# A change to a kernel

A Trainium2 kernel in raw Bass. Each change is traced through the code before it is run; then its result is given, and at the end why.

## The inputs

From the reference program:

~~~python
kernel_name = 'mk_decoder_preln_d1_seqx_r4_fb8ff1'
~~~

The reference program's inputs, by name, type and shape:

~~~text
x: float32 [64, 128, 256]
ctx_1024: float32 [64, 128, 256]
mask_BxSxS2_ik1: int32 [64, 128, 128]
L0_attn_w_q: float32 [256, 256]
L0_attn_w_k: float32 [256, 64]
L0_attn_w_v: float32 [256, 64]
L0_attn_w_o: float32 [256, 256]
L0_attn_g: float32 [256]
L0_xattn_Wq: float32 [1024, 256]
L0_xattn_bq: float32 [1024]
L0_xattn_Wk: float32 [1024, 256]
L0_xattn_bk: float32 [1024]
L0_xattn_Wv: float32 [1024, 256]
L0_xattn_bv: float32 [1024]
L0_xattn_Wo: float32 [256, 1024]
L0_xattn_bo: float32 [256]
L0_ffn_weight: float32 [256, 256]
L0_ffn_bias: float32 [256]
~~~

## The kernel

This version passes the check below. Parts that the changes do not touch are left out, as marked.

~~~python
from contextlib import ExitStack
import numpy as np
import concourse.bass as bass
from concourse import mybir
F32 = mybir.dt.float32
F32R = mybir.dt.float32r
BF16 = mybir.dt.bfloat16
I32 = mybir.dt.int32
ALU = mybir.AluOpType
ACT = mybir.ActivationFunctionType
AX_X = mybir.AxisListType.X
P = 128
B, S, D = 64, 128, 256
KC = D // P
PAIR = 2
UNITS = B // PAIR
HEADS, KV, DH = 16, 4, 16
DX = 1024
XC = DX // P
GROUPS = 4
W = PAIR * D
# ... lines 22 to 33 left out
MAGIC = 1.5 * 2.0 ** 20
# ... lines 35 to 46 stand in the diff
    def back(self, k):
        return Step(self.n - k, self.mod - k)
    def live(self):
        return not isinstance(self.n, int) or 0 <= self.n < UNITS
def at_least(eng, sem, n):
    if not isinstance(n, int) or n > 0:
        eng.wait_ge(sem, n)
# ... lines 54 to 65 left out
def decoder_layer(nc, x_d, ctx_d, mask_d, wq_d, wk_d, wv_d, wo_d, g_d, Wq_d, bq_d, Wk_d, bk_d,
                  Wv_d, bv_d, Wo_d, bo_d, fw_d, fb_d, const_d, out_d):
    with ExitStack() as stack:
        def sb(name, shape, dt=F32):
            return stack.enter_context(nc.sbuf_tensor(name, [P] + shape, dt))
        def sem(name):
            return stack.enter_context(nc.semaphore(name))
        const = sb("const", [C_END])
        ident = const[:, C_ID:C_ID + P]
        rope_q = const[:, C_RQ:C_RQ + P]
        rope_k = const[:, C_RK:C_RK + 2 * P].rearrange("p (v n) -> p v n", v=2)
        ident_bf = sb("ident_bf", [P], BF16)
# ... lines 78 to 88 stand in the diff
        u_0 = sb("u_0", [1])
# ... lines 90 to 96 stand in the diff
        x = sb("x", [4, PAIR, D])
# ... lines 98 to 100 left out
        stats = sb("stats", [3, PAIR, 6])
# ... lines 102 to 111 stand in the diff
        kS = sb("kS", [2, 2, 2, PAIR, P], F32R)
        V = sb("V", [2, PAIR, KV, 2 * DH])
        top = sb("top", [PAIR, GROUPS, 2, 2])
        topN = sb("topN", [PAIR, 2, P], BF16)
        topT = sb("topT", [PAIR, 2, P], BF16)
# ... lines 117 to 124 stand in the diff
        e_bias = sb("e_bias", [2, PAIR])
        a = sb("a", [2, PAIR, P])
# ... lines 127 to 133 stand in the diff
        inv_scale = sb("inv_scale", [PAIR * NB])
# ... lines 135 to 143 stand in the diff
        Wk = place_a[:, XC * D:].rearrange("p (j n) -> p j n", **chunks)
        Wv = place_b[:, 0:XC * D].rearrange("p (j n) -> p j n", **chunks)
        Wo = place_b[:, XC * D:].rearrange("p (j n) -> p j n", j=KC)
# ... lines 147 to 153 stand in the diff
        x1, x1b, xn2, xn3 = (place_c[:, k * 2 * W:(k + 1) * 2 * W]
                             .rearrange("p (r b n) -> p r b n", r=2, b=PAIR) for k in range(4))
# ... lines 156 to 162 stand in the diff
        y_out = [sem(f"y_out{r}") for r in range(2)]
        stacked = [sem(f"stacked{r}") for r in range(2)]
        attn_in, Wo_in, score_in, value_in, rest_in = (
# ... lines 166 to 171 stand in the diff
        rstd_done = [sem(f"rstd_done{i}") for i in range(3)]
        xn_done = [sem(f"xn_done{i}") for i in range(3)]
        v_done = sem("v_done")
        high_done = [sem("q_high_done"), sem("k_high_done")]
        low_done = [sem("q_low_done"), sem("k_low_done")]
        s1_done = [sem(f"s1_done{b}") for b in range(PAIR)]
        max_done = [sem(f"max_done{b}") for b in range(PAIR)]
        hi_done = [sem(f"hi_done{b}") for b in range(PAIR)]
        top_done = [sem(f"top_done{b}") for b in range(PAIR)]
        s2_done = [sem(f"s2_done{b}") for b in range(PAIR)]
# ... lines 182 to 188 stand in the diff
        quant = sem("quant")
        quo_done, rnd_done = sem("quo_done"), sem("rnd_done")
        xd_done = sem("xd_done")
        set_pool, set_dve = sem("set_pool"), sem("set_dve")
        set_pe, set_act = sem("set_pe"), sem("set_act")
        x_u = x_d.rearrange("(u b) s d -> u s b d", b=PAIR)
        ctx_u = ctx_d.rearrange("(u b) s d -> u s b d", b=PAIR)
# ... lines 196 to 205 stand in the diff
                return w.rearrange("(c p) n -> p c n", c=c)
            def row_everywhere(v):
                return v.rearrange("(a n) -> a n", a=1).broadcast_to([P, D])
            def load_x(t):
                at_least(sp, out["wo"], t.n - 3)
                sp.dma_start(x[:, t.mod, :, :], x_u[t.n]).then_inc(x_in[t.mod], 16)
            load_x(Step(0, 0))
            sp.dma_start(const[:], const_d).then_inc(attn_in, 16)
# ... lines 214 to 221 stand in the diff
                sp.dma_start(b_cols[:, n, :], b_d.rearrange("(p j) -> p j", j=XC)).then_inc(score_in, 16)
            for w, w_d, arrived in ((Wq, Wq_d, score_in), (Wk, Wk_d, score_in), (Wv, Wv_d, value_in)):
                sp.dma_start(w[:], w_d.rearrange("(p j) n -> p j n", j=XC)).then_inc(arrived, 16)
            sp.dma_start(y_bias[:], row_everywhere(bo_d)).then_inc(rest_in, 16)
            sp.dma_start(f_bias[:], row_everywhere(fb_d)).then_inc(rest_in, 16)
            sp.dma_start(fw[:], rows(fw_d, KC)).then_inc(rest_in, 16)
            sp.dma_start(wo[:], rows(wo_d, KC)).then_inc(rest_in, 16)
# ... lines 229 to 268 left out
        def _(pe):
            mm, tr = nc.tensor.matmul, nc.tensor.transpose
            def score_side():
# ... lines 272 to 278 left out
                pe.wait_ge(set_act, 1)
                for c in range(KC):
                    for j in range(XC):
# ... lines 282 to 288 stand in the diff
                              start=(j == 0), stop=(j == XC - 1))
                for j in range(XC):
                    last = mm(ps_s[:, 1, D:D + 1], b_wide[:, 0, j, :], b_cols[:, 0, j:j + 1],
                              start=(j == 0), stop=(j == XC - 1))
                for c in range(KC):
                    for j in range(XC):
                        last = mm(ps_s[:, 1, D + 1 + c:D + 2 + c], Wk[:, j, c * P:(c + 1) * P],
# ... lines 296 to 302 stand in the diff
                for c in range(KC):
                    for j in range(XC):
                        last = mm(ps_f[:, 1, c * D:(c + 1) * D], Wv[:, j, c * P:(c + 1) * P],
                                  WoT[:, j, :], start=(j == 0), stop=(j == XC - 1))
                last.then_inc(set_pe, 1)
                for j in range(XC):
                    last = mm(ps_f[:, 3, 0:D], b_wide[:, 1, j, :], WoT[:, j, :],
# ... lines 310 to 334 stand in the diff
                v = t.back(lag)
                if not v.live():
                    return
                at_least(pe, ready, count(v))
                bank_free(t, name)
                for c in range(KC):
                    for b in range(PAIR):
                        k = c * PAIR + b
                        last = tr(bank(name)[:, k * P:(k + 1) * P], src(v, b, c), ident)
                last.then_inc(done[name], 1)
            def products(t, lag, name, lhsT, w, waits):
                v = t.back(lag)
                if not v.live():
                    return
                for sm in waits:
                    at_least(pe, sm, v.n + 1)
                bank_free(t, name)
                for b in range(PAIR):
                    for c in range(KC):
# ... lines 354 to 359 stand in the diff
                    return
                r = v.mod % 2
                if b == 0:
                    pe.wait_ge(stacked[r], STACK * (v.n - r) + 2 * STACK)
# ... lines 364 to 373 left out
            def transpose_max(t, b):
                v = t.back(2)
                if not v.live():
                    return
                name = f"mT{b}"
                pe.wait_ge(top_done[b], v.n + 1)
                bank_free(t, name)
                to = bank(name)[:, 0:P].bitcast(BF16)
                for ch in range(2):
                    last = tr(to[:, ch * P:(ch + 1) * P], topN[:, b, ch, :], ident_bf[:])
                last.then_inc(done[name], 1)
            def scores(t, b):
# ... lines 386 to 390 left out
                for g in range(GROUPS):
                    for h in range(2):
                        to = ps_s[:, g, h * 256:(h + 1) * 256]
# ... lines 394 to 396 left out
            def weighted_values(t, b):
                v = t.back(2)
                if not v.live():
                    return
# ... lines 401 to 407 stand in the diff
                    last = mm(bank(name)[32 * kv:32 * kv + 32, :], V[:, v.mod % 2, b, kv, :], pr,
                              start=True, stop=True)
                last.then_inc(done[name], 1)
            def transpose_out(t, b):
# ... lines 412 to 417 left out
                for k in range(4):
                    last = tr(bank(name)[:, k * P:(k + 1) * P], O[:, b, k * P:(k + 1) * P], ident)
                last.then_inc(done[name], 1)
            def step(t):
# ... lines 422 to 457 stand in the diff
                    pe.wait_ge(out["ot0"], t.n - 2)
                transposes(t, 3, "snT", lambda v, b, c: s[:, b, c * P:(c + 1) * P],
                           out["ot1"], lambda v: v.n + 1)
                v = t.back(4)
                if v.live():
                    pe.wait_ge(out["G"], v.n + 1)
                    bank_free(t, "e")
                    for b in range(PAIR):
                        for c in range(KC):
# ... lines 467 to 479 stand in the diff
                    bank_free(t, "aT")
                    for b in range(PAIR):
                        last = tr(bank("aT")[:, b * P:(b + 1) * P], a[:, v.mod % 2, b, :], ident)
                    last.then_inc(done["aT"], 1)
                weighted_values(t, 1)
                v = t.back(4)
                if v.live():
                    pe.wait_ge(out["aT"], v.n + 1)
                    pe.wait_ge(out["U"], v.n + 1)
                    bank_free(t, "au")
                    for b in range(PAIR):
# ... lines 491 to 503 stand in the diff
            def copy(to, src):
                return nc.scalar.activation(to, src, ACT.Copy)
            def score_side():
                for g in range(GROUPS):
                    act.wait_ge(set_pe, g + 1)
# ... lines 509 to 515 stand in the diff
                v = t.back(lag)
                if v.live():
                    act.wait_ge(done[name], v.n + 1)
# ... lines 519 to 524 stand in the diff
                    act.wait_ge(done[f"mT{b}"], v.n + 1)
                    at_least(act, s2_done[b], 4 * v.n)
                    copy(topT[:, b, :, :], bank(f"mT{b}")[:, 0:P].bitcast(BF16))\
                        .then_inc(out[f"mT{b}"], 1)
            def exps(t, b):
                v = t.back(2)
                if v.live():
                    at_least(act, done[f"pv{b}"], v.n)
                    for g in range(GROUPS):
                        act.wait_ge(s2_done[b], 4 * v.n + g + 1)
                        nc.scalar.activation(prob[:, b, g, :, :, :], ps_s[:, g, :], ACT.Exp,
                                             scale=INV_SQRT_D).then_inc(exp_done[b], 1)
            def take_values(t, b):
                v = t.back(2)
                if v.live():
                    act.wait_ge(done[f"pv{b}"], v.n + 1)
                    at_least(act, done[f"ot{b}"], v.n)
                    copy(O[:, b, :], bank(f"pv{b}")).then_inc(out[f"pv{b}"], 1)
            def step(t):
# ... lines 544 to 555 stand in the diff
                    at_least(act, done["e"], v.n - 1)
                    for c in range(KC):
                        last = nc.scalar.activation(GT[:, v.mod % 2, c, :, :],
# ... lines 559 to 569 stand in the diff
                    act.wait_ge(e_bias_done, v.n + 1)
                    at_least(act, done["aT"], v.n - 1)
                    at_least(act, a_rec_done, v.n - 1)
                    for b in range(PAIR):
                        last = nc.scalar.activation(a[:, r, b, :], em[:, r, b, :], ACT.Exp,
                                                    scale=INV_SQRT_DX, bias=e_bias[:, r, b:b + 1],
# ... lines 576 to 590 stand in the diff
# ... lines 591 to 594 left out
        def _(dve):
# ... lines 596 to 614 left out
            def round_to_step(m):
# ... lines 616 to 621 stand in the diff
                    .then_inc(set_dve, 1)
                V_.tensor_copy(ident_bf[:], ident).then_inc(set_dve, 1)
                V_.tensor_copy(sel[:], const[:, C_SEL:C_END].rearrange("p (g v n) -> p g v n",
# ... lines 625 to 631 stand in the diff
                V_.tensor_copy(G_bias[:], ps_s[:, 1, D + 1:D + 1 + KC]).then_inc(set_dve, 1)
            def value_side():
# ... lines 634 to 636 left out
                for c in range(KC):
                    V_.tensor_tensor(wo[:, c, c * P:(c + 1) * P], wo[:, c, c * P:(c + 1) * P], ident,
                                     ALU.add).then_inc(set_dve, 1)
# ... lines 640 to 654 stand in the diff
# ... lines 655 to 666 left out
            def normalise(n, v, src, to):
                r = v.mod % 2
                dve.wait_ge(rstd_done[n], v.n + 1)
                for b in range(PAIR):
                    last = V_.tensor_scalar(to[:, b, :], src[:, b, :], mv[:, n, r, b, 0:1],
                                            rstd[:, n, r, b:b + 1], ALU.subtract, ALU.mult)
                last.then_inc(xn_done[n], 1)
            def maxima(t, b):
# ... lines 675 to 684 left out
                part = topN[:, b, :, :].rearrange("p c (g v two) -> p g c v two", g=GROUPS, two=2)
# ... lines 686 to 689 left out
            def divide_by_sums(t, b):
# ... lines 691 to 696 left out
                V_.reciprocal(O_rec[:, b, :].unsqueeze(2), heads[:, :, DH:DH + 1]).then_inc(rec_done, 1)
                at_least(dve, done["snT"], v.n)
                dve.wait_ge(rec_done, 2 * v.n + b + 1)
                V_.tensor_tensor(s[:, b, :].rearrange("p (h d) -> p h d", d=DH), heads[:, :, 0:DH],
                                 wide(O_rec[:, b, :].unsqueeze(2), [P, HEADS, DH]), ALU.mult)\
                    .then_inc(out[name], 1)
# ... lines 703 to 714 stand in the diff
                w = t.back(5)
# ... lines 716 to 735 stand in the diff
# ... lines 736 to 742 left out
# ... lines 743 to 748 stand in the diff
                if v.live():
                    r = v.mod % 2
                    dve.wait_ge(mask_in[r], 8 * (v.n - r) + 16)
                    V_.tensor_scalar(masked[:, r, :], mask[:, r, :], 0, None, ALU.is_equal)\
# ... lines 753 to 766 stand in the diff
# ... lines 767 to 773 left out
                if w.live():
                    q = w.mod % 2
                    dve.wait_ge(done["wo"], w.n + 1)
                    at_least(dve, x1b_done, w.n - 1)
                    V_.tensor_tensor(x1[:, q, :, :], bank("wo"), x[:, w.mod, :, :], ALU.add)\
                        .then_inc(out["wo"], 1)
# ... lines 780 to 783 left out
                if w.live():
                    dve.wait_ge(out["wo"], w.n + 1)
                    start_moments(1, x1[:, q, :, :])
                if v.live():
                    dve.wait_ge(e_max_done, v.n + 1)
                    V_.tensor_scalar(e_bias[:, r, :], e_top[:, r, :], -INV_SQRT_DX, None, ALU.mult)\
# ... lines 790 to 798 stand in the diff
                    at_least(dve, done["trx2"], v.n - 1)
                    normalise(1, v, x1[:, r, :, :], xn2[:, r, :, :])
                    dve.wait_ge(xn_done[1], v.n + 1)
# ... lines 802 to 814 stand in the diff
                    at_least(dve, x2b_done, v.n - 1)
                    for b in range(PAIR):
                        last = V_.scalar_tensor_tensor(x2[:, r, b, :], bank("au")[:, b * D:(b + 1) * D],
                                                       a_rec[:, r, b:b + 1], x1b[:, r, b, :],
                                                       ALU.mult, ALU.add)
                    last.then_inc(out["au"], 1)
                    dve.wait_ge(out["au"], v.n + 1)
# ... lines 822 to 829 left out
                    V_.tensor_tensor(y[:, r, :, :], bank("ffn"), x2b[:, r, :, :], ALU.add)\
# ... lines 831 to 833 left out
        def _(pool):
            G_ = nc.gpsimd
# ... lines 836 to 845 left out
            def to_values(m, to):
                pool.wait_ge(quant, QUANT * m + 6)
                G_.tensor_tensor(rnd[:], rnd[:], step_c[:], ALU.subtract).then_inc(rnd_done, 1)
                pool.wait_ge(rnd_done, m + 1)
                G_.tensor_tensor(blocks(to), rnd[:], wide(scale[:].unsqueeze(2), FLAT),
                                 ALU.mult).then_inc(xd_done, 1)
# ... lines 852 to 858 stand in the diff
                    r = v.mod % 2
                    pool.wait_ge(var_done[n], v.n + 1)
# ... lines 861 to 890 stand in the diff
                    r = v.mod % 2
                    at_least(pool, out["ffn"], v.n - 1)
# ... lines 893 to 896 left out
def shape_constants():
# ... lines 898 to 903 left out
    rows = np.tile(rope.T, (P // DH, 1))
# ... lines 905 to 934 left out
~~~

## The check

Each version is built for the chip and then run in the instruction-level simulator with its race detector on. The run must end, and the outputs must be finite and agree with the reference within bounds. A version can fail by a data race, a semaphore race, a deadlock, NaN or inf, wrong values, a read of memory that it has not written, or a refusal by the build. The simulator fills memory that was never written with NaN and refuses most reads of bytes that still belong to an earlier tile. The race detector takes semaphore waits and drains, with what follows from them, as order. Queue order serves between TensorE's matmuls and transposes, except in the row-tile case below; on another engine it does not order a compute instruction's write after an earlier compute instruction's read, whatever the distance. It also counts as data races, when nothing orders them, two engines on one PSUM bank and 32-partition quadrant, reads included; two matmuls from different row tiles of one tiling mode into one bank and quadrant; and two Pool instructions in which different Q7 cores both read or both write the same 16 partitions, the cores being counted from each operand's start partition. A wait on an engine's compute instruction covers its earlier compute instructions. Most reads of SBUF or PSUM bytes last written under another tensor's name are refused, padding included.

## Change 1, to the kernel above

~~~diff
--- before.py
+++ after.py
@@ -35,12 +35,13 @@
 TIE = 2.0 ** -19
 EXPONENT = 0x7F800000
 C_ID, C_RQ, C_RK, C_SEL, C_END = 0, P, 2 * P, 4 * P, 12 * P
-FILLS = [("q", 1), ("kv", 1), ("mT0", 2), ("ot0", 3),
-         ("ot1", 3), ("G", 4), ("snT", 3), ("e", 4),
-         ("pv0", 2), ("wo", 3), ("mT1", 2), ("trc", 3),
-         ("U", 3), ("aT", 4), ("pv1", 2), ("au", 4),
-         ("trd", 5), ("trx2", 3), ("trx", 0), ("ffn", 5)]
-NAMES = [f for f, _ in FILLS]
+FILLS = [("q", 1, 0), ("kv", 1, 1), ("mT0", 2, 2), ("ot0", 3, 3), ("ot1", 3, 0),
+         ("V", 1, 2), ("G", 4, 1), ("snT", 3, 2), ("e", 4, 3), ("trc", 3, 1), ("pv0", 2, 0),
+         ("mT1", 2, 2), ("wo", 3, 3), ("trx", 0, 1), ("U", 3, 0), ("trd", 5, 2),
+         ("aT", 4, 3), ("pv1", 2, 1), ("au", 4, 2), ("trx2", 3, 0), ("ffn", 5, 3)]
+NAMES = [name for name, _, _ in FILLS]
+BANK = {name: at for name, _, at in FILLS}
+PARTED = {"snT": 0, "trd": 1, "trx2": 0, "trx": 2}
 class Step:
     def __init__(self, n, mod):
         self.n, self.mod = n, mod % 4
@@ -78,11 +79,14 @@
         sel = sb("sel", [GROUPS, 2, P], BF16)
         g_col = sb("g_col", [KC])
         wq = sb("wq", [KC, D])
-        wk = sb("wk", [KC, KV * DH])
-        wv = sb("wv", [KC, KV * DH])
+        wkv = sb("wkv", [KC, 2 * KV * DH])
         wo = sb("wo", [KC, D])
+        wq_HL = sb("wq_HL", [2, KC, D], F32R)
+        wkv_HL = sb("wkv_HL", [2, KC, 2 * KV * DH], F32R)
+        wo_HL = sb("wo_HL", [2, KC, D], F32R)
+        M_HL = sb("M_HL", [2, KC, D], F32R)
+        wdT_HL = sb("wdT_HL", [2, KC, D], F32R)
         b_cols = sb("b_cols", [3, XC])
-        M = sb("M", [KC, D])
         N = sb("N", [KC, D])
         G_bias = sb("G_bias", [KC])
         u_row = sb("u_row", [D])
@@ -90,7 +94,6 @@
         y_bias = sb("y_bias", [D])
         f_bias = sb("f_bias", [D])
         fw = sb("fw", [KC, D])
-        wdT = sb("wdT", [KC, D])
         minus_half = sb("minus_half", [PAIR])
         fill = sb("fill", [PAIR * P])
         carrier = sb("carrier", [2])
@@ -102,10 +105,11 @@
         mv = sb("mv", [3, 2, PAIR, 2])
         var = sb("var", [3, 2, PAIR])
         rstd = sb("rstd", [3, 2, PAIR])
-        xn = sb("xn", [2, PAIR, D])
-        xnT = sb("xnT", [2, KC, PAIR * P])
-        qT = sb("qT", [2, 2, PAIR, P])
-        kT = sb("kT", [2, 2, PAIR, P])
+        xn = sb("xn", [PAIR, D])
+        xnT = sb("xnT", [2, KC, PAIR * P], F32R)
+        qT = sb("qT", [2, PAIR, P])
+        kT = sb("kT", [2, PAIR, P])
+        vT = sb("vT", [PAIR, P])
         qHL = sb("qHL", [2, 2, 2, PAIR, P], F32R)
         kHL = sb("kHL", [2, 2, 2, PAIR, P], F32R)
         qS = sb("qS", [2, GROUPS, 2, PAIR, P], F32R)
@@ -117,8 +121,9 @@
         O = sb("O", [PAIR, 4 * P])
         O_rec = sb("O_rec", [PAIR, HEADS])
         s = sb("s", [PAIR, D])
-        sT = sb("sT", [2, KC, PAIR, P])
+        sT = sb("sT", [2, KC, PAIR, P], F32R)
         u_prod = sb("u_prod", [PAIR, D])
+        u_sum = sb("u_sum", [PAIR])
         u = sb("u", [2, PAIR])
         em = sb("em", [2, PAIR, P])
         e_top = sb("e_top", [2, PAIR])
@@ -127,7 +132,7 @@
         a_sum = sb("a_sum", [2, PAIR])
         a_rec = sb("a_rec", [2, PAIR])
         aT = sb("aT", [2, PAIR, P])
-        x2 = sb("x2", [2, PAIR, D])
+        xn2T = sb("xn2T", [2, KC, PAIR * P], F32R)
         x2b = sb("x2b", [2, PAIR, D])
         amax = sb("amax", [PAIR * NB])
         scale = sb("scale", [PAIR * NB])
@@ -135,9 +140,10 @@
         quo = sb("quo", [PAIR * NB, BLOCK])
         step_c = sb("step_c", [PAIR * NB, BLOCK])
         rnd = sb("rnd", [PAIR * NB, BLOCK])
-        xd = sb("xd", [2, PAIR, D])
-        xdT = sb("xdT", [2, KC, PAIR, P])
+        xd = sb("xd", [PAIR, D])
+        xdT = sb("xdT", [2, KC, PAIR, P], F32R)
         y = sb("y", [2, PAIR, D])
+        staged = sb("staged", [3, W])
         place_a, place_b, place_c = (sb(f"place_{n}", [4 * W * 2]) for n in "abc")
         chunks = dict(j=XC, n=D)
         Wq = place_a[:, 0:XC * D].rearrange("p (j n) -> p j n", **chunks)
@@ -147,7 +153,7 @@
         WoT = place_c[:, 0:XC * D].rearrange("p (j n) -> p j n", **chunks)
         b_wide = place_c[:, XC * D:].rearrange("p (v j n) -> p v j n", v=2, j=XC)
         prob = place_a[:, :].rearrange("p (b g v c q) -> p b g v c q", b=PAIR, g=GROUPS, v=2, c=2)
-        xn2T = place_b[:, 0:2 * W].rearrange("p (r c n) -> p r c n", r=2, c=KC)
+        x2 = place_b[:, 0:2 * W].rearrange("p (r b n) -> p r b n", r=2, b=PAIR)
         GT, ctxT = (place_b[:, k * 2 * W:(k + 1) * 2 * W]
                     .rearrange("p (r c b n) -> p r c b n", r=2, c=KC, b=PAIR) for k in (1, 2))
         U = place_b[:, 6 * W:].rearrange("p (r b n) -> p r b n", r=2, b=PAIR)
@@ -156,7 +162,7 @@
         ps_s = stack.enter_context(nc.psum_tensor("ps_s", [P, GROUPS, 512], F32))
         ps_f = stack.enter_context(nc.psum_tensor("ps_f", [P, 4, 512], F32))
         def bank(name):
-            return ps_f[:, NAMES.index(name) % 4, :]
+            return ps_f[:, BANK[name], :]
         x_in = [sem(f"x_in{r}") for r in range(4)]
         cx_in = [sem(f"cx_in{r}") for r in range(2)]
         mask_in = [sem(f"mask_in{r}") for r in range(2)]
@@ -166,6 +172,7 @@
             sem(f"{n}_in") for n in ("attn", "Wo", "score", "value", "rest"))
         done = {f: sem(f"{f}_done") for f in NAMES}
         out = {f: sem(f"{f}_out") for f in NAMES}
+        low = {f: sem(f"{f}_low") for f in PARTED}
         st_done = [sem(f"st_done{i}") for i in range(3)]
         mv_done = [sem(f"mv_done{i}") for i in range(3)]
         var_done = [sem(f"var_done{i}") for i in range(3)]
@@ -182,7 +189,7 @@
         exp_done = [sem(f"exp_done{b}") for b in range(PAIR)]
         rec_done = sem("rec_done")
         x1b_done, x2b_done = sem("x1b_done"), sem("x2b_done")
-        u_done = sem("u_done")
+        u_sum_done, u_done = sem("u_sum_done"), sem("u_done")
         masked_done, where_done = sem("masked_done"), sem("where_done")
         e_max_done, e_bias_done = sem("e_max_done"), sem("e_bias_done")
         a_done, a_rec_done = sem("a_done"), sem("a_rec_done")
@@ -196,10 +203,10 @@
         mask_u = mask_d.rearrange("(u b) s t -> u s b t", b=PAIR)
         out_u = out_d.rearrange("(u b) s d -> u s b d", b=PAIR)
         block = stack.enter_context(nc.Block())
-        K_ROWS = slice(0, KV * DH)
+        K_ROWS, V_ROWS = slice(0, KV * DH), slice(KV * DH, 2 * KV * DH)
         STACK = 24 * 16 // 2
         QUANT = 6
-        SET_DVE = 12
+        SET_DVE = 19
         @block.sync
         def _(sp):
             def rows(w, c):
@@ -214,8 +221,9 @@
             sp.dma_start(g_col[:], g_d.rearrange("(c p) -> p c", p=P),
                          allow_slow_non_contiguous=True).then_inc(attn_in, 16)
             sp.dma_start(wq[:], rows(wq_d, KC)).then_inc(attn_in, 16)
-            sp.dma_start(wk[:], rows(wk_d, KC)).then_inc(attn_in, 16)
-            sp.dma_start(wv[:], rows(wv_d, KC)).then_inc(attn_in, 16)
+            for n, w_d in enumerate((wk_d, wv_d)):
+                sp.dma_start(wkv[:, :, n * KV * DH:(n + 1) * KV * DH], rows(w_d, KC))\
+                    .then_inc(attn_in, 16)
             load_x(Step(1, 1))
             sp.dma_start(Wo[:], rows(Wo_d, KC)).then_inc(Wo_in, 16)
             for n, b_d in enumerate((bq_d, bk_d, bv_d)):
@@ -282,7 +290,7 @@
                         last = mm(ps_s[:, 0, c * D:(c + 1) * D], Wq[:, j, c * P:(c + 1) * P],
                                   Wk[:, j, :], start=(j == 0), stop=(j == XC - 1))
                 last.then_inc(set_pe, 1)
-                pe.wait_ge(set_dve, 4)
+                pe.wait_ge(set_dve, 7)
                 pe.wait_ge(set_act, 2)
                 for j in range(XC):
                     last = mm(ps_s[:, 1, 0:D], b_wide[:, 0, j, :], Wq[:, j, :],
@@ -296,7 +304,7 @@
                                   b_cols[:, 0, j:j + 1], start=(j == 0), stop=(j == XC - 1))
                 last.then_inc(set_pe, 1)
                 pe.wait_ge(set_act, 4)
-                pe.wait_ge(set_dve, 8)
+                pe.wait_ge(set_dve, 12)
             def value_side():
                 pe.wait_ge(value_in, 16)
                 pe.wait_ge(out["kv"], 2)
@@ -310,25 +318,25 @@
                               start=(j == 0), stop=(j == XC - 1))
                 last.then_inc(set_pe, 1)
                 pe.wait_ge(xd_done, 1)
-                pe.wait_ge(set_dve, SET_DVE)
+                pe.wait_ge(set_dve, SET_DVE - 1)
                 for c in range(KC):
                     for o in range(KC):
                         last = tr(ps_f[:, 3, c * D + o * P:c * D + (o + 1) * P],
-                                  xd[:, 1, o, c * P:(c + 1) * P], ident)
+                                  xd[:, o, c * P:(c + 1) * P], ident)
                 last.then_inc(set_pe, 1)
-                pe.wait_ge(set_act, 5)
+                pe.wait_ge(set_dve, SET_DVE)
             pe.wait_ge(attn_in, 16 * 5)
-            pe.wait_ge(set_dve, 3)
+            pe.wait_ge(set_dve, 6)
             def bank_free(t, name):
                 n = NAMES.index(name)
                 while True:
-                    n -= 4
+                    n -= 1
                     if n < 0:
                         n, t = n + len(FILLS), t.back(1)
                     if isinstance(t.n, int) and t.n < 0:
                         return
-                    before, lag = FILLS[n]
-                    if t.back(lag).live():
+                    before, lag, at = FILLS[n]
+                    if at == BANK[name] and t.back(lag).live():
                         at_least(pe, out[before], t.n - lag + 1)
                         return
             def transposes(t, lag, name, src, ready, count, dtype=F32):
@@ -354,6 +362,11 @@
                         last = mm(bank(name)[:, b * D:(b + 1) * D], lhsT(v, b, c), w[:, c, :],
                                   start=(c == 0), stop=(c == KC - 1))
                 last.then_inc(done[name], 1)
+            def product_of_parts(to, lhsT, rhs):
+                terms = [(i, j, c) for c in range(KC) for i, j in ((0, 0), (0, 1), (1, 0))]
+                for n, (i, j, c) in enumerate(terms):
+                    last = mm(to, lhsT(i, c), rhs(j, c), start=(n == 0), stop=(n == len(terms) - 1))
+                return last
             def scores_for_max(t, b):
                 v = t.back(2)
                 if not v.live():
@@ -401,7 +414,7 @@
                 name = f"pv{b}"
                 pe.wait_ge(exp_done[b], 4 * v.n + 4)
                 if b == 0:
-                    pe.wait_ge(v_done, v.n + 1)
+                    pe.wait_ge(out["V"], v.n + 1)
                 bank_free(t, name)
                 for kv in range(KV):
                     pr = prob[:, b, kv // 2::2, kv % 2, :, :].rearrange("p g c q -> p c g q")
@@ -422,36 +435,36 @@
                 scores_for_max(t, 0)
                 v = t.back(1)
                 if v.live():
-                    r = v.mod % 2
-                    pe.wait_ge(out["trx"], v.n + 1)
+                    pe.wait_ge(low["trx"], v.n + 1)
                     bank_free(t, "q")
                     for ch in range(2):
-                        for c in range(KC):
-                            last = mm(bank("q")[:, ch * 256:(ch + 1) * 256], wq[:, c, ch * P:(ch + 1) * P],
-                                      xnT[:, r, c, :], start=(c == 0), stop=(c == KC - 1))
+                        last = product_of_parts(bank("q")[:, ch * 256:(ch + 1) * 256],
+                                                lambda i, c: wq_HL[:, i, c, ch * P:(ch + 1) * P],
+                                                lambda j, c: xnT[:, j, c, :])
                     last.then_inc(done["q"], 1)
                     bank_free(t, "kv")
-                    for b in range(PAIR):
-                        for c in range(KC):
-                            mm(bank("kv")[:, 256 + 64 * b:320 + 64 * b],
-                               xnT[:, r, c, b * P:(b + 1) * P], wv[:, c, :],
-                               start=(c == 0), stop=(c == KC - 1))
-                    for c in range(KC):
-                        last = mm(bank("kv")[0:KV * DH, 0:256], wk[:, c, :], xnT[:, r, c, :],
-                                  start=(c == 0), stop=(c == KC - 1))
-                    last.then_inc(done["kv"], 1)
+                    product_of_parts(bank("kv")[:, 0:256], lambda i, c: wkv_HL[:, i, c, :],
+                                     lambda j, c: xnT[:, j, c, :]).then_inc(done["kv"], 1)
                 transpose_max(t, 0)
                 transpose_out(t, 0)
                 transpose_out(t, 1)
                 scores(t, 0)
-                v = t.back(4)
-                if v.live():
-                    pe.wait_ge(out["trx2"], v.n + 1)
+                v = t.back(1)
+                if v.live():
+                    pe.wait_ge(v_done, v.n + 1)
+                    bank_free(t, "V")
+                    for b in range(PAIR):
+                        last = tr(bank("V")[:, 64 * b:64 * b + 64], vT[V_ROWS, b, :],
+                                  ident[V_ROWS, V_ROWS])
+                    last.then_inc(done["V"], 1)
+                v = t.back(4)
+                if v.live():
+                    pe.wait_ge(low["trx2"], v.n + 1)
                     bank_free(t, "G")
                     for c in range(KC):
-                        for k in range(KC):
-                            last = mm(bank("G")[:, c * 256:(c + 1) * 256], M[:, k, c * P:(c + 1) * P],
-                                      xn2T[:, v.mod % 2, k, :], start=(k == 0), stop=(k == KC - 1))
+                        last = product_of_parts(bank("G")[:, c * 256:(c + 1) * 256],
+                                                lambda i, k: M_HL[:, i, k, c * P:(c + 1) * P],
+                                                lambda j, k: xn2T[:, j, k, :])
                     last.then_inc(done["G"], 1)
                 scores_for_max(t, 1)
                 if t.back(3).live():
@@ -467,13 +480,25 @@
                             last = mm(bank("e")[:, b * P:(b + 1) * P], GT[:, v.mod % 2, c, b, :],
                                       ctxT[:, v.mod % 2, c, b, :], start=(c == 0), stop=(c == KC - 1))
                     last.then_inc(done["e"], 1)
-                weighted_values(t, 0)
-                products(t, 3, "wo", lambda v, b, c: sT[:, v.mod % 2, c, b, :], wo, [out["snT"]])
-                transpose_max(t, 1)
                 transposes(t, 3, "trc", lambda v, b, c: cx[:, v.mod % 2, b, c * P:(c + 1) * P],
                            cx_in[t.back(3).mod % 2], lambda v: 8 * (v.n - v.mod % 2) + 16)
+                weighted_values(t, 0)
+                transpose_max(t, 1)
                 scores(t, 1)
+                v = t.back(3)
+                if v.live():
+                    pe.wait_ge(low["snT"], v.n + 1)
+                    bank_free(t, "wo")
+                    for b in range(PAIR):
+                        last = product_of_parts(bank("wo")[:, b * D:(b + 1) * D],
+                                                lambda i, c: sT[:, i, c, b, :],
+                                                lambda j, c: wo_HL[:, j, c, :])
+                    last.then_inc(done["wo"], 1)
+                transposes(t, 0, "trx", lambda v, b, c: xn[:, b, c * P:(c + 1) * P],
+                           xn_done[0], lambda v: v.n + 1)
                 products(t, 3, "U", lambda v, b, c: ctxT[:, v.mod % 2, c, b, :], N, [out["trc"]])
+                transposes(t, 5, "trd", lambda v, b, c: xd[:, b, c * P:(c + 1) * P],
+                           xd_done, lambda v: v.n + 2)
                 v = t.back(4)
                 if v.live():
                     pe.wait_ge(a_done, v.n + 1)
@@ -491,13 +516,17 @@
                         last = mm(bank("au")[:, b * D:(b + 1) * D], aT[:, v.mod % 2, b, :],
                                   U[:, v.mod % 2, b, :], start=True, stop=True)
                     last.then_inc(done["au"], 1)
-                transposes(t, 5, "trd", lambda v, b, c: xd[:, v.mod % 2, b, c * P:(c + 1) * P],
-                           xd_done, lambda v: v.n + 2)
                 transposes(t, 3, "trx2", lambda v, b, c: xn2[:, v.mod % 2, b, c * P:(c + 1) * P],
                            xn_done[1], lambda v: v.n + 1)
-                transposes(t, 0, "trx", lambda v, b, c: xn[:, v.mod % 2, b, c * P:(c + 1) * P],
-                           xn_done[0], lambda v: v.n + 1)
-                products(t, 5, "ffn", lambda v, b, c: xdT[:, v.mod % 2, c, b, :], wdT, [out["trd"]])
+                v = t.back(5)
+                if v.live():
+                    pe.wait_ge(low["trd"], v.n + 1)
+                    bank_free(t, "ffn")
+                    for b in range(PAIR):
+                        last = product_of_parts(bank("ffn")[:, b * D:(b + 1) * D],
+                                                lambda i, c: xdT[:, i, c, b, :],
+                                                lambda j, c: wdT_HL[:, j, c, :])
+                    last.then_inc(done["ffn"], 1)
             steps(pe, step, score_side, value_side)
         @block.scalar
         def _(act):
@@ -509,7 +538,7 @@
                     copy(WoT[:, 2 * g:2 * g + 2, :], ps_s[:, g, :]).then_inc(set_act, 1)
             def value_side():
                 act.wait_ge(set_pe, 9)
-                copy(wdT[:], ps_f[:, 3, :]).then_inc(set_act, 1)
+                copy(wdT_HL[:, 0, :, :], ps_f[:, 3, :]).then_inc(set_act, 1)
                 act.wait_ge(set_dve, SET_DVE)
             act.wait_ge(set_pool, 5)
             def take(t, lag, name, to, free):
@@ -519,6 +548,20 @@
                     for sm in free:
                         at_least(act, sm, v.n - 1)
                     copy(to(v.mod % 2), bank(name)).then_inc(out[name], 1)
+            def take_parts(t, lag, name, to, reader):
+                v = t.back(lag)
+                if v.live():
+                    slot = PARTED[name]
+                    act.wait_ge(done[name], v.n + 1)
+                    at_least(act, done[reader], v.n)
+                    copy(to, bank(name))
+                    if name == "snT":
+                        at_least(act, low["trx2"], v.n)
+                    elif name == "trx2":
+                        act.wait_ge(low["snT"], v.n + 1)
+                    else:
+                        at_least(act, low[name], v.n)
+                    copy(staged[:, slot, :], bank(name)).then_inc(out[name], 1)
             def take_max(t, b):
                 v = t.back(2)
                 if v.live():
@@ -544,12 +587,23 @@
                 v = t.back(1)
                 if v.live():
                     act.wait_ge(done["kv"], v.n + 1)
+                    at_least(act, done["V"], v.n)
+                    copy(vT[V_ROWS, :, :], bank("kv")[V_ROWS, 0:256]).then_inc(v_done, 1)
+                take_max(t, 0)
+                if v.live():
+                    r = v.mod % 2
+                    at_least(act, stacked[r], STACK * (v.n - r))
+                    act.wait_ge(out["q"], v.n + 1)
+                    copy(qHL[:, r, 0, :, :, :], qT[:]).then_inc(high_done[0], 1)
+                    act.wait_ge(out["kv"], v.n + 1)
+                    copy(kHL[K_ROWS, r, 0, :, :, :], kT[K_ROWS]).then_inc(high_done[1], 1)
+                exps(t, 0)
+                if v.live():
+                    act.wait_ge(done["V"], v.n + 1)
                     at_least(act, done["pv1"], v.n - 1)
                     copy(V[:, v.mod % 2, :, :, 0:DH],
-                         bank("kv")[:, 256:384].rearrange("p (b k d) -> p b k d", b=PAIR, k=KV))\
-                        .then_inc(v_done, 1)
-                take_max(t, 0)
-                exps(t, 0)
+                         bank("V")[:, 0:128].rearrange("p (b k d) -> p b k d", b=PAIR, k=KV))\
+                        .then_inc(out["V"], 1)
                 v = t.back(4)
                 if v.live():
                     act.wait_ge(done["G"], v.n + 1)
@@ -559,11 +613,22 @@
                                                     bank("G")[:, c * 256:(c + 1) * 256],
                                                     ACT.Identity, bias=G_bias[:, c:c + 1])
                     last.then_inc(out["G"], 1)
-                take(t, 3, "snT", lambda r: sT[:, r, :, :, :], [done["wo"]])
+                take_parts(t, 3, "snT", sT[:, 0, :, :, :], "wo")
+                v = t.back(4)
+                if v.live():
+                    r = v.mod % 2
+                    act.wait_ge(done["e"], v.n + 1)
+                    act.wait_ge(u_done, v.n + 1)
+                    at_least(act, a_done, v.n - 1)
+                    for b in range(PAIR):
+                        last = nc.scalar.activation(em[:, r, b, :], bank("e")[:, b * P:(b + 1) * P],
+                                                    ACT.Identity, bias=u[:, r, b:b + 1])
+                    last.then_inc(out["e"], 1)
+                take(t, 3, "trc", lambda r: ctxT[:, r, :, :, :], [done["e"], done["U"]])
                 take_values(t, 0)
                 take_max(t, 1)
-                take(t, 3, "trc", lambda r: ctxT[:, r, :, :, :], [done["e"], done["U"]])
                 exps(t, 1)
+                take_parts(t, 0, "trx", xnT[:, 0, :, :], "kv")
                 v = t.back(4)
                 if v.live():
                     r = v.mod % 2
@@ -576,15 +641,14 @@
                                                     accum_out=a_sum[:, r, b:b + 1])
                     last.then_inc(a_done, 1)
                 take(t, 3, "U", lambda r: U[:, r, :, :], [done["au"]])
+                take_parts(t, 5, "trd", xdT[:, 0, :, :, :], "ffn")
                 v = t.back(4)
                 if v.live():
                     act.wait_ge(done["aT"], v.n + 1)
                     at_least(act, done["au"], v.n - 1)
                     copy(aT[:, v.mod % 2, :, :], bank("aT")[:, 0:256]).then_inc(out["aT"], 1)
                 take_values(t, 1)
-                take(t, 5, "trd", lambda r: xdT[:, r, :, :, :], [done["ffn"]])
-                take(t, 3, "trx2", lambda r: xn2T[:, r, :, :], [done["G"]])
-                take(t, 0, "trx", lambda r: xnT[:, r, :, :], [done["kv"]])
+                take_parts(t, 3, "trx2", xn2T[:, 0, :, :], "G")
             steps(act, step, score_side, value_side)
         def wide(ap, shape):
             return ap.broadcast_to(shape)
@@ -616,6 +680,11 @@
                 dve.wait_ge(quant, QUANT * m + 5)
                 V_.scalar_tensor_tensor(rnd[:], quo[:], -TIE, step_c[:], ALU.add, ALU.add)\
                     .then_inc(quant, 1)
+            def split(w_, parts, n):
+                V_.tensor_copy(parts[:, 0, :, :], w_).then_inc(set_dve, 1)
+                dve.wait_ge(set_dve, n)
+                V_.tensor_tensor(parts[:, 1, :, :], w_, parts[:, 0, :, :].bitcast(F32), ALU.subtract)\
+                    .then_inc(set_dve, 1)
             def score_side():
                 dve.wait_ge(score_in, 16 * 5)
                 V_.tensor_copy(b_wide[:], wide(b_cols[:, 1:3, :].unsqueeze(3), [P, 2, XC, P]))\
@@ -625,7 +694,7 @@
                                                                        g=GROUPS, v=2))\
                     .then_inc(set_dve, 1)
                 dve.wait_ge(set_pe, 5)
-                V_.tensor_copy(M[:], ps_s[:, 0, :]).then_inc(set_dve, 1)
+                split(ps_s[:, 0, :].rearrange("p (c n) -> p c n", c=KC), M_HL, 10)
                 dve.wait_ge(set_pe, 6)
                 V_.tensor_copy(u_row[:], ps_s[:, 1, 0:D])
                 V_.tensor_copy(u_0[:], ps_s[:, 1, D:D + 1])
@@ -640,15 +709,24 @@
                 power_below(0)
                 grid_step(0)
                 round_to_step(0)
+                dve.wait_ge(set_dve, 14)
+                split(wo[:], wo_HL, 15)
                 dve.wait_ge(set_pe, 7)
                 V_.tensor_copy(N[:], ps_f[:, 1, :]).then_inc(set_dve, 1)
                 dve.wait_ge(set_pe, 8)
                 V_.tensor_tensor(y_bias[:], ps_f[:, 3, 0:D], y_bias[:], ALU.add).then_inc(set_dve, 1)
+                dve.wait_ge(set_act, 5)
+                V_.tensor_tensor(wdT_HL[:, 1, :, :],
+                                 ps_f[:, 3, :].rearrange("p (c n) -> p c n", c=KC),
+                                 wdT_HL[:, 0, :, :].bitcast(F32), ALU.subtract).then_inc(set_dve, 1)
                 dve.wait_ge(set_dve, SET_DVE)
             dve.wait_ge(attn_in, 16 * 5)
-            for w_ in (wq, wv, wk):
+            for w_ in (wq, wkv):
                 V_.tensor_tensor(w_[:], w_[:], wide(g_col[:].unsqueeze(2), [P, KC, w_.shape[2]]),
                                  ALU.mult).then_inc(set_dve, 1)
+            dve.wait_ge(set_dve, 2)
+            split(wq[:], wq_HL, 3)
+            split(wkv[:], wkv_HL, 5)
             dve.wait_ge(set_pool, 5)
             def carry_wait():
                 V_.tensor_copy(carrier[:, 0:1], carrier[:, 1:2])
@@ -703,12 +781,10 @@
             def step(t):
                 maxima(t, 0)
                 v = t.back(1)
-                r = v.mod % 2
-                if v.live():
-                    at_least(dve, stacked[r], STACK * (v.n - r))
-                    at_least(dve, low_done[0], v.n - 1)
+                if v.live():
+                    at_least(dve, low_done[0], v.n)
                     dve.wait_ge(done["q"], v.n + 1)
-                    V_.tensor_tensor(qT[:, r, :, :, :].rearrange("p c b n -> p (c b) n"),
+                    V_.tensor_tensor(qT[:].rearrange("p c b n -> p (c b) n"),
                                      bank("q").rearrange("p (k n) -> p k n", n=P),
                                      wide(rope_q.unsqueeze(1), [P, 4, P]), ALU.mult)\
                         .then_inc(out["q"], 1)
@@ -716,20 +792,14 @@
                 if w.live():
                     normalise(2, w, x2[:, w.mod % 2, :, :], xn3[:, w.mod % 2, :, :])
                 if v.live():
-                    dve.wait_ge(out["q"], v.n + 1)
-                    V_.tensor_copy(qHL[:, r, 0, :, :, :], qT[:, r, :, :, :]).then_inc(high_done[0], 1)
-                    at_least(dve, low_done[1], v.n - 1)
+                    at_least(dve, low_done[1], v.n)
                     dve.wait_ge(v_done, v.n + 1)
-                    V_.tensor_tensor(kT[K_ROWS, r, :, :, :],
+                    V_.tensor_tensor(kT[K_ROWS],
                                      wide(bank("kv")[K_ROWS, 0:256].rearrange("p (b n) -> p b n", b=PAIR)
                                           .unsqueeze(1), [KV * DH, 2, PAIR, P]),
                                      wide(rope_k[K_ROWS].unsqueeze(2), [KV * DH, 2, PAIR, P]), ALU.mult)\
                         .then_inc(out["kv"], 1)
                 divide_by_sums(t, 0)
-                if v.live():
-                    dve.wait_ge(out["kv"], v.n + 1)
-                    V_.tensor_copy(kHL[K_ROWS, r, 0, :, :, :], kT[K_ROWS, r, :, :, :])\
-                        .then_inc(high_done[1], 1)
                 divide_by_sums(t, 1)
                 if w.live():
                     dve.wait_ge(xn_done[2], w.n + 1)
@@ -743,6 +813,9 @@
                 if t.live():
                     finish_moments(0, t, 1.0 + RMS_EPS, LN_EPS * RMS_EPS)
                 maxima(t, 1)
+                if t.live():
+                    at_least(dve, done["trx"], t.n)
+                    normalise(0, t, x[:, t.mod, :, :], xn[:])
                 if w.live():
                     power_below(w.n + 1)
                 v = t.back(4)
@@ -753,14 +826,6 @@
                         .then_inc(masked_done, 1)
                 if w.live():
                     grid_step(w.n + 1)
-                if v.live():
-                    dve.wait_ge(done["e"], v.n + 1)
-                    dve.wait_ge(u_done, v.n + 1)
-                    at_least(dve, a_done, v.n - 1)
-                    for b in range(PAIR):
-                        last = V_.tensor_scalar(em[:, r, b, :], bank("e")[:, b * P:(b + 1) * P],
-                                                u[:, r, b:b + 1], u_0[:, 0:1], ALU.add, ALU.add)
-                    last.then_inc(out["e"], 1)
                 if w.live():
                     round_to_step(w.n + 1)
                 if v.live():
@@ -790,9 +855,6 @@
                         .then_inc(e_bias_done, 1)
                 if w.live():
                     finish_moments(1, w, 1.0, LN_EPS)
-                if t.live():
-                    at_least(dve, done["trx"], t.n - 1)
-                    normalise(0, t, x[:, t.mod, :, :], xn[:, t.mod % 2, :, :])
                 v = t.back(3)
                 if v.live():
                     r = v.mod % 2
@@ -802,13 +864,20 @@
                     for b in range(PAIR):
                         last = V_.scalar_tensor_tensor(u_prod[:, b, :], xn2[:, r, b, :], 1.0, u_row[:],
                                                        ALU.mult, ALU.mult,
-                                                       accum_out=u[:, r, b:b + 1])
-                    last.then_inc(u_done, 1)
+                                                       accum_out=u_sum[:, b:b + 1])
+                    last.then_inc(u_sum_done, 1)
                 v = t.back(4)
                 if v.live():
                     r = v.mod % 2
                     dve.wait_ge(a_done, v.n + 1)
                     V_.reciprocal(a_rec[:, r, :], a_sum[:, r, :]).then_inc(a_rec_done, 1)
+                v = t.back(3)
+                if v.live():
+                    dve.wait_ge(u_sum_done, v.n + 1)
+                    V_.tensor_scalar(u[:, v.mod % 2, :], u_sum[:], u_0[:, 0:1], None, ALU.add)\
+                        .then_inc(u_done, 1)
+                v = t.back(4)
+                if v.live():
                     dve.wait_ge(done["au"], v.n + 1)
                     dve.wait_ge(a_rec_done, v.n + 1)
                     dve.wait_ge(x1b_done, v.n + 1)
@@ -852,7 +921,7 @@
             def value_side():
                 pool.wait_ge(rest_in, 16 * 4)
                 to_quotients(0, fw[:])
-                to_values(0, xd[:, 1, :, :])
+                to_values(0, xd[:])
                 pool.wait_ge(set_dve, SET_DVE)
             def root(n, v):
                 if v.live():
@@ -861,30 +930,46 @@
                     at_least(pool, xn_done[n], v.n - 1)
                     G_.tensor_tensor(rstd[:, n, r, :], var[:, n, r, :], minus_half[:], ALU.pow)\
                         .then_inc(rstd_done[n], 1)
+            def take_low(t, lag, name, parts):
+                v = t.back(lag)
+                if v.live():
+                    pool.wait_ge(out[name], v.n + 1)
+                    G_.tensor_tensor(parts[1], staged[:, PARTED[name], :], parts[0].bitcast(F32),
+                                     ALU.subtract).then_inc(low[name], 1)
+            def by_part(ap, pattern):
+                return [ap[:, part].rearrange(pattern) for part in range(2)]
+            xnT_parts = by_part(xnT, "p c n -> p (c n)")
+            sT_parts = by_part(sT, "p c b n -> p (c b n)")
+            xn2T_parts = by_part(xn2T, "p c n -> p (c n)")
+            xdT_parts = by_part(xdT, "p c b n -> p (c b n)")
             def step(t):
                 v = t.back(1)
                 if v.live():
                     r = v.mod % 2
                     for n, (full, parts, rows) in enumerate(((qT, qHL, slice(0, P)), (kT, kHL, K_ROWS))):
                         pool.wait_ge(high_done[n], v.n + 1)
-                        G_.tensor_tensor(parts[rows, r, 1, :, :, :], full[rows, r, :, :, :],
+                        G_.tensor_tensor(parts[rows, r, 1, :, :, :], full[rows],
                                          parts[rows, r, 0, :, :, :].bitcast(F32), ALU.subtract)\
                             .then_inc(low_done[n], 1)
                 v = t.back(5)
                 if v.live():
                     to_quotients(v.n + 1, xn3[:, v.mod % 2, :, :])
                 root(0, t)
-                if v.live():
-                    at_least(pool, done["trd"], v.n - 1)
-                    to_values(v.n + 1, xd[:, v.mod % 2, :, :])
+                take_low(t, 3, "snT", sT_parts)
+                if v.live():
+                    at_least(pool, done["trd"], v.n)
+                    to_values(v.n + 1, xd[:])
                 v = t.back(3)
                 root(1, v)
+                take_low(t, 0, "trx", xnT_parts)
                 if v.live():
                     r = v.mod % 2
                     at_least(pool, out["au"], v.n - 1)
                     G_.tensor_tensor(x1b[:, r, :, :], x1[:, r, :, :],
                                      wide(y_bias[:].unsqueeze(1), [P, PAIR, D]), ALU.add)\
                         .then_inc(x1b_done, 1)
+                take_low(t, 5, "trd", xdT_parts)
+                take_low(t, 3, "trx2", xn2T_parts)
                 v = t.back(4)
                 root(2, v)
                 if v.live():
~~~

### Trace

1. The hunks in the diff's order.
 - `FILLS` gains an explicit bank and a fill `V`. `BANK` and `PARTED` are new.
 - SBUF: `wkv`, five `*_HL` weight pairs, `vT`, `u_sum` and `staged` are added. `M` and `wdT` go. `xn`, `qT`, `kT` and `xd` lose a slot. `xnT`, `sT`, `xdT` and `xn2T` become high/low F32R pairs. `x2` and `xn2T` swap places.
 - `bank(name)` uses `BANK`. Semaphores `low[...]` and `u_sum_done` are new, and `SET_DVE` goes from 12 to 19.
 - SP loads `wkv` in two column halves.
 - PE: changed setup counts, a new `bank_free` scan, `product_of_parts`, the `V` transposes, moved `wo`, `trx`, `trd`, `trc`.
 - ACT: `take_parts`, `vT`, the high q/k parts, `em`.
 - DVE: `split`, an earlier normalise 0, `u` in two stages.
 - Pool: `take_low` four times, single-slot `xd` and `qT`/`kT`.

2. Setup counts on `set_dve`. Scaling `wq` and `wkv` gives 2, `split(wq…, 3)` 3 and 4, `split(wkv…, 5)` 5 and 6, so PE's `wait_ge(set_dve, 6)` fits. `b_wide` is 7, `ident_bf` 8, `sel` 9, `split(…, M_HL, 10)` 10 and 11, `G_bias` 12, so PE's 7 and 12 fit. On the value side two `wo` adds reach 14, `split(wo…, 15)` gives 15 and 16, `N` 17, `y_bias` 18, `wdT_HL` low 19. PE waits 18 before its transposes into bank 3, and 19 after them. Every count agrees.

3. Does the setup tail deadlock? PE increments `set_pe` to 9. ACT's `wait_ge(set_pe, 9)` then copies to `wdT_HL[:, 0]` and brings `set_act` to 5. DVE waits 5, subtracts, and brings `set_dve` to 19, which the others await. There is no cycle, and the ACT and DVE reads of bank 3 are ordered by `set_act`.

4. Does the PE order match `FILLS`? PE issues q, kv, mT0, ot0, ot1, V, G, snT, e, trc, pv0, mT1, wo, trx, U, trd, aT, pv1, au, trx2, ffn. That is the list. By bank:
 - 0: q, ot1, pv0, U, trx2
 - 1: kv, G, trc, trx, pv1
 - 2: mT0, V, snT, mT1, trd, au
 - 3: ot0, e, wo, aT, ffn

 `bank_free` walks back one entry at a time and stops at the nearest live one with `at == BANK[name]`. For `kv` at t=10 it wraps to pv1 of t=9, lag 2, and waits for `out["pv1"]` at 8, which is unit 7. That is right for per-step fills.

5. `staged` slot 0 serves both snT and trx2. For unit 5, snT waits `low["trx2"]` at 5 (units 0 to 4), and trx2 waits `low["snT"]` at 6. Slots 1 and 2 wait on their own `low` at v.n. For the parts, `at_least(act, done[reader], v.n)` holds back the high write. Pool's low write waits for `out[name]`, which follows that wait, and PE waits for `low[name]`. Both halves are covered.

6. Operand legality. Pool reads `staged` and the high part, both SBUF, never PSUM. The DVE `split` of `M` has one PSUM input and one SBUF input. The `V` transposes take `vT[V_ROWS]` and `ident[V_ROWS, V_ROWS]`, both starting at partition 64, and write 64 columns per pair member in bank 2. `vT` rows 64 to 127 are written by ACT before `v_done`. No refusal shows here.

7. Cross-engine waits in a middle step, t=10. ACT gives `v_done` for unit 9 before it waits for `out["kv"]`. DVE waits `v_done`, then writes `kT`, so ACT and DVE are also kept apart on bank 1. PE's `wo` waits `low["snT"]`, which Pool gives after `root(0, t)`. DVE's moments for that root come before `maxima(t, 1)`. ACT's `em` for unit 6 needs `u_done` 7, which DVE gave at step 9. No cycle appears.

8. The explicit bank map also affects fills that are not in `FILLS`: `value_side` on PE writes `ps_f[:, 1, …]` and `ps_f[:, 3, …]` directly, without `bank_free`. Its only waits before the first matmul are `pe.wait_ge(value_in, 16)` and `pe.wait_ge(out["kv"], 2)`. Where does it run? The `steps` helper is left out. `out["kv"]` reaches 2 with unit 1, which PE fills at t=2, so the call cannot precede step 2's kv. `wo` and `U` of unit 0 at t=3 need `wo_HL` and `N`, which `value_side` makes, so it has to run before those. As a whole-step callback it stands between steps 2 and 3.

9. Which fills have used bank 1 by then? Under the old `index % 4` rule, bank 1 held kv (lag 1), G (4), wo (3), aT (4) and trx2 (3). Up to t=2 only kv was live, so `out["kv"]` at 2 covered it. Under the new map bank 1 also holds trx (lag 0) and pv1 (lag 2). At t=2 PE fills bank 1 with kv of unit 1, then trx of unit 2, then pv1 of unit 0. Bank 3 has lags of 3 or more only, so it is still free.

10. Is ACT's read of those fills ordered before the `value_side` matmuls by anything else? For pv1, `take_values(t, 1)` waits `done["pv1"]` at 1, then runs `copy(O[:, b, :], bank(f"pv{b}")).then_inc(out["pv1"], 1)`. PE does not wait for `out["pv1"]` at 1 until a later `bank_free`. After `weighted_values(t, 1)` at t=2, the rest of the step (`au` lag 4, `trx2` lag 3, `ffn` lag 5) is not live and adds no wait. `value_in` is a DMA semaphore and `out["kv"]` is a DVE one given earlier in the step, before pv1 was filled. Neither says that ACT has read pv1.

11. Trx of unit 2 is safer: pv1's `bank_free` waits for `out["trx"]` at 3 before overwriting it. The gap is therefore pv1 of unit 0. PE then issues `mm(ps_f[:, 1, c * D:(c + 1) * D], Wv…, WoT…, start=(j == 0))` over all 512 columns and 128 partitions while ACT's copy of the same bank is unordered with it. The Trainium skill's PSUM page says that a TensorE write and a ScalarE access on one bank and quadrant are not arbitrated and must be guarded by semaphore.

12. Could the value side fall later than t=2 and pick up a wait? At t=3, kv's `bank_free` would wait for `out["pv1"]`, but `U` of t=3 reads `N` and `wo` reads `wo_HL`, with no wait there of their own. A whole `step(3)` before `value_side` would read those weights early. The placement stands.

13. Weighing. The handshakes of the parts, the counts and the per-step bank order all close. The setup write to bank 1 kept its `out["kv"]` guard while the new map put pv1 there. No semaphore orders ACT's read of pv1, unit 0, with the following matmuls, so the detector should report it on any schedule, early in the run. The forecast is a data race on PSUM bank 1.

Verdict before the run: it fails with a data race (chance of passing: 7 in 100).

### Result

The version failed with a data race.

~~~text
PsumBankConflict: PSUM bank conflict (core 0): Activation READ(ps_f) and the earlier PE WRITE(ps_f) both use PSUM bank 5, partitions 0-31, and nothing orders them: the earlier instruction is PE instruction #177 and engine Activation is only synchronized with PE instructions through #176.
Prior Instruction I-823 :  PE Matmult wait:S[kv_out]>=2 out=[dt.float32@ps_f_set+512:[[2048, 128], [1, 256]]] in=[dt.float32@place_c_set:[[4096, 128], [1, 256]], dt.float32@place_b_set:[[4096, 128], [1, 128]]] start_tensor_calc=True stop_tensor_calc=False tile_size=(128, 128) tile_position=(0, 0) 
Current Instruction I-3414 : ACT Activation wait:S[pv1_done]>=1 out=[dt.float32@O_set+512:[[1024, 128], [1, 512]]] in=[dt.float32@ps_f_set+512:[[2048, 128], [1, 512]], 0, 1, 0] func=ActivationFunctionType.Copy  update:S[pv1_out]++1
~~~

## Trying a fix

Steps 9 to 11 found this. PE instruction #177, I-823, is `value_side`'s matmul after `wait:S[kv_out]>=2`. ACT's I-3414 is unit 0's `copy(O[:, b, :], …)`, waiting `S[pv1_done]>=1`. Both use PSUM bank 5. The repair needs PE to wait for that copy's `out["pv1"]`.

~~~diff
--- before.py
+++ after.py
@@ -309,4 +309,5 @@
                 pe.wait_ge(value_in, 16)
                 pe.wait_ge(out["kv"], 2)
+                pe.wait_ge(out["pv1"], 1)
                 for c in range(KC):
                     for j in range(XC):
~~~

ACT's first `pv1_out` increment follows its read of `pv1`, so the new wait orders the setup matmuls behind it. ACT reaches that copy in step 2, before its own `value_side`, so no cycle should arise. Bank 3 has no earlier live fill. No count or space changes. The remaining risk is a later fault hidden by this early stop, perhaps in the reordered normalise and quantise handshakes, whose helpers are left out. Chance of passing: 77 in 100.

The patched version passed the check.

The run confirms that ordering PE after unit 0's copy closes the race and that nothing it hid fails the check; the version was not run on a chip. It is a cure and gives up only the overlap of that copy with the setup matmuls. That ACT reaches the copy before its `value_side` rested on the left-out `steps`. The forecast calls the normalise helper left out, but `def normalise(n, v, src, to):` is printed.

## Why change 1 failed

The rule is in the check and in the Trainium skill's page on PSUM: TensorE and ScalarE on one bank and quadrant are not arbitrated and must be semaphore-guarded. Before the change `index % 4` put pv1, at index 14, in bank 2, and in bank 1 only kv was live by t=2, so the kv wait was enough.

A chip can be harmed where the two overlap or the matmuls come first: a collision error with wrong reads, or unit 0's pv1 overwritten before it is copied.

The trace in hindsight. Steps 8 to 11 decided it, and they hold. Recounted, `bank_free` for pv1 at t=2 waits for `out["trx"]` at 3, and the `set_dve` counts 6, 7, 12, 18 and 19 agree.

Step 8 put `value_side` between steps 2 and 3 by inference, since `steps` is left out. The message supports it: the matmul comes directly after the last PE instruction that the pv1 wait covers.

Step 6 saw no refusal in the partition-64 transposes of V. The patched version keeps them as they are and passed, so the check accepts them.

To carry over. When PSUM fills are reassigned to banks, recheck code that writes a bank by a fixed index outside the allocation helper. Some wait, direct or through another engine, must order that write after the last use of the bank under the new map by another engine.
